# A change to a kernel

A Trainium2 kernel in Tile. Each change is traced through the code before it is run; then its result is given, and at the end why.

## The inputs

From the reference program:

~~~python
kernel_name = 'mk_xattn_seq_d1_seqx_r4_95ed9b'
~~~

The reference program's inputs, by name, type and shape:

~~~text
x: float32 [4, 512, 512]
ctx_2048: float32 [4, 512, 512]
mask_BxS2_bf1: bool [4, 512]
L0_xattn_ln1_w: float32 [512]
L0_xattn_ln1_b: float32 [512]
L0_xattn_q_w: float32 [512, 512]
L0_xattn_q_b: float32 [512]
L0_xattn_k_w: float32 [512, 512]
L0_xattn_k_b: float32 [512]
L0_xattn_v_w: float32 [512, 512]
L0_xattn_v_b: float32 [512]
L0_xattn_cproj_w: float32 [512, 512]
L0_xattn_cproj_b: float32 [512]
L0_xattn_ln2_w: float32 [512]
L0_xattn_ln2_b: float32 [512]
L0_xattn_fc_w: float32 [512, 2048]
L0_xattn_fc_b: float32 [2048]
L0_xattn_proj_w: float32 [2048, 512]
L0_xattn_proj_b: float32 [512]
~~~

## The kernel

This version passes the check below.

~~~python
from contextlib import ExitStack
import numpy as np
import concourse.bass as bass
import concourse.tile as tile
from concourse import mybir
from concourse.bass import ts
from concourse.masks import make_identity
from concourse._compat import with_exitstack
F32 = mybir.dt.float32
U8 = mybir.dt.uint8
AF = mybir.ActivationFunctionType
ALU = mybir.AluOpType
PSUM = bass.MemoryType.PSUM
FMAX = float(np.finfo(np.float32).max)
EPS = 1e-5
P = 128
B, L, D, H = 4, 512, 512, 16
HD = D // H
INNER = 4 * D
NT = L // P
ND = D // P
NG = ND
HG = H // NG
NF = INNER // P
LN1W, LN1B, QB, KB, LN2W, LN2B, FCB = 0, 4, 8, 12, 16, 20, 24
NVEC = 24 + NF
@with_exitstack
def xattn_block(ctx: ExitStack, tc: tile.TileContext, x, enc, mask, q_w, k_w, v_w, c_w, fc_w, p_w, vecs, rows, out):
    nc = tc.nc
    scale = float(np.float32(1.0) / np.sqrt(HD).astype(np.float32))
    const = ctx.enter_context(tc.tile_pool(name="const", bufs=1))
    hpool = ctx.enter_context(tc.tile_pool(name="hidden", bufs=1))
    actp = ctx.enter_context(tc.tile_pool(name="act", bufs=2))
    small = ctx.enter_context(tc.tile_pool(name="small", bufs=4))
    ps_tp = ctx.enter_context(tc.tile_pool(name="ps_tp", bufs=2, space=PSUM))
    ps_acc = ctx.enter_context(tc.tile_pool(name="ps_acc", bufs=3, space=PSUM))
    ident = const.tile([P, P], F32, tag="ident", name="ident")
    make_identity(nc, ident)
    eps = const.tile([P, 1], F32, tag="eps", name="eps")
    nc.vector.memset(eps, EPS)
    vec = const.tile([P, NVEC], F32, tag="vec", name="vec")
    row = const.tile([P, 3, D], F32, tag="row", name="row")
    fcw = const.tile([P, ND, INNER], F32, tag="fcw", name="fcw")
    hid = [hpool.tile([P, NT, D], F32, tag=f"hid{b}", name=f"hid{b}") for b in range(B)]
    turn = [0]
    def evacuate(dst, src):
        turn[0] ^= 1
        if turn[0]:
            nc.vector.tensor_copy(dst, src)
        else:
            nc.scalar.copy(dst, src)
    def ln_stats(b, which):
        mv = small.tile([P, NT, 2], F32, tag="mv", name=f"mv{which}_{b}")
        for t in range(NT):
            st = small.tile([P, 6], F32, tag="st", name=f"st{which}_{b}_{t}")
            nc.vector.bn_stats(st, hid[b][:, t, :])
            nc.vector.bn_aggr(mv[:, t, :], st)
        sd = small.tile([P, NT], F32, tag="sd", name=f"sd{which}_{b}")
        nc.scalar.activation(sd, mv[:, :, 1], AF.Sqrt, bias=eps, scale=1.0)
        rs = small.tile([P, NT], F32, tag="rs", name=f"rs{which}_{b}")
        nc.vector.reciprocal(rs, sd)
        return mv, rs
    def ln_tile(b, t, which, stats, dst):
        mv, rs = stats
        w, bi = (LN1W, LN1B) if which == 1 else (LN2W, LN2B)
        xn = actp.tile([P, D], F32, tag="xn", name=f"xn{which}_{b}_{t}")
        nc.vector.tensor_scalar(xn, hid[b][:, t, :], mv[:, t, 0:1], rs[:, t : t + 1], ALU.subtract, ALU.mult)
        tp = ps_tp.tile([P, ND, P], F32, tag="tp", name=f"tpx{which}_{b}_{t}")
        for d in range(ND):
            nc.tensor.transpose(tp[:, d, :], xn[:, ts(d, P)], ident)
        on_dve = t % 2
        for d in range(ND):
            o = dst[:, d, ts(t, P)]
            wd, bd = vec[:, w + d : w + d + 1], vec[:, bi + d : bi + d + 1]
            if on_dve:
                nc.vector.tensor_scalar(o, tp[:, d, :], wd, bd, ALU.mult, ALU.add)
            else:
                nc.scalar.activation(o, tp[:, d, :], AF.Identity, bias=bd, scale=wd)
        nc.gpsimd.tensor_tensor(hid[b][:, t, :], hid[b][:, t, :], row[:, which, :], ALU.add)
    def act_T(b, which):
        return actp.tile([P, ND, L], F32, tag="actT", name=f"actT{which}_{b}")
    yT = {}
    def ln2_pieces(b):
        state = {}
        def first():
            yT[b] = act_T(b, 2)
            state["st"] = ln_stats(b, 2)
        return [first] + [lambda t=t: ln_tile(b, t, 2, state["st"], yT[b]) for t in range(NT)]
    with ExitStack() as actx:
        wp = actx.enter_context(tc.tile_pool(name="wp", bufs=1))
        kv = actx.enter_context(tc.tile_pool(name="kv", bufs=2))
        raw = actx.enter_context(tc.tile_pool(name="raw", bufs=4))
        one = actx.enter_context(tc.tile_pool(name="one", bufs=1))
        prob = actx.enter_context(tc.tile_pool(name="prob", bufs=8))
        ps_sc = actx.enter_context(tc.tile_pool(name="ps_sc", bufs=3, space=PSUM))
        wq, wk, wv, wc = (wp.tile([P, ND, D], F32, tag=n, name=n) for n in ("wq", "wk", "wv", "wc"))
        m8 = wp.tile([P, B, L], U8, tag="m8", name="m8")
        def load_x(b):
            for t in range(NT):
                nc.sync.dma_start(out=hid[b][:, t, :], in_=x[b, ts(t, P), :])
        encs = {}
        def load_enc(b):
            for t in range(NT):
                e = raw.tile([P, D], F32, tag="enc", name=f"enc_{b}_{t}")
                nc.sync.dma_start(out=e, in_=enc[b, ts(t, P), :])
                encs[b, t] = e
        def load_w(dst, src):
            nc.gpsimd.dma_start(out=dst, in_=src.rearrange("(c p) n -> p c n", p=P))
        load_enc(0)
        nc.sync.dma_start(out=vec, in_=vecs)
        nc.sync.dma_start(out=row, in_=rows[None, :, :].broadcast_to([P, 3, D]))
        load_x(0)
        nc.sync.dma_start(out=m8, in_=mask[None, :, :].broadcast_to([P, B, L]))
        load_w(wv, v_w)
        load_w(wk, k_w)
        load_w(wq, q_w)
        for b in range(1, B):
            load_x(b)
        load_w(wc, c_w)
        load_w(fcw, fc_w)
        S = {}
        def prep_enc(b, t):
            if t == 0:
                S["eT", b] = actp.tile([P, ND, L], F32, tag="actT", name=f"encT_{b}")
                S["V", b] = kv.tile([P, NT, D], F32, tag="V", name=f"V_{b}")
            eT = S["eT", b]
            tp = ps_tp.tile([P, ND, P], F32, tag="tp", name=f"tpe_{b}_{t}")
            for d in range(ND):
                nc.tensor.transpose(tp[:, d, :], encs[b, t][:, ts(d, P)], ident)
            evacuate(eT[:, :, ts(t, P)], tp)
            acc = ps_acc.tile([P, D], F32, tag="acc", name=f"accv_{b}_{t}")
            for d in range(ND):
                nc.tensor.matmul(acc, eT[:, d, ts(t, P)], wv[:, d, :], start=(d == 0), stop=(d == ND - 1))
            nc.vector.tensor_tensor(S["V", b][:, t, :], acc, row[:, 0, :], ALU.add)
        def prep_x(b, t):
            if t == 0:
                S["xT", b] = act_T(b, 1)
                S["st", b] = ln_stats(b, 1)
                mb = kv.tile([P, L], F32, tag="mb", name=f"mb_{b}")
                nc.vector.tensor_scalar(mb, m8[:, b, :], 0.0, FMAX, ALU.is_equal, ALU.mult)
                S["mb", b] = mb
            ln_tile(b, t, 1, S["st", b], S["xT", b])
        def prep_k(b, g):
            kT = kv.tile([P, L], F32, tag="kT", name=f"kT_{b}_{g}")
            acc = ps_acc.tile([P, L], F32, tag="acc", name=f"acck_{b}_{g}")
            for d in range(ND):
                nc.tensor.matmul(acc, wk[:, d, ts(g, P)], S["eT", b][:, d, :], start=(d == 0), stop=(d == ND - 1))
            nc.scalar.activation(kT, acc, AF.Identity, bias=vec[:, KB + g : KB + g + 1], scale=1.0)
            S["kT", b, g] = kT
        def prep_q(b, g):
            qT = kv.tile([P, L], F32, tag="qT", name=f"qT_{b}_{g}")
            acc = ps_acc.tile([P, L], F32, tag="acc", name=f"accq_{b}_{g}")
            for d in range(ND):
                nc.tensor.matmul(acc, wq[:, d, ts(g, P)], S["xT", b][:, d, :], start=(d == 0), stop=(d == ND - 1))
            nc.vector.tensor_scalar(qT, acc, vec[:, QB + g : QB + g + 1], -scale, ALU.add, ALU.mult)
            S["qT", b, g] = qT
        def prep_batch(b):
            return (
                [lambda t=t: prep_enc(b, t) for t in range(NT)]
                + [lambda t=t: prep_x(b, t) for t in range(NT)]
                + [lambda: prep_k(b, 0), lambda: prep_q(b, 0)]
            )
        def softmax(b, g, qt):
            if qt == 0:
                S["sums", b, g] = small.tile([P, NT, HG], F32, tag="sums", name=f"sums_{b}_{g}")
            qT, kT, sums = S["qT", b, g], S["kT", b, g], S["sums", b, g]
            scs = []
            for h in range(HG):
                sc = ps_sc.tile([P, L], F32, tag="sc", name=f"sc_{b}_{g}_{qt}_{h}")
                r = slice(h * HD, (h + 1) * HD)
                nc.tensor.matmul(sc, qT[r, ts(qt, P)], kT[r, :], start=True, stop=True)
                scs.append(sc)
            ps = []
            for h in range(HG):
                s = prob.tile([P, L], F32, tag="s", name=f"s_{b}_{g}_{qt}_{h}")
                mn = small.tile([P, 1], F32, tag="mn", name=f"mn_{b}_{g}_{qt}_{h}")
                nc.vector.tensor_tensor_reduce(
                    out=s, in0=scs[h], in1=S["mb", b], scale=1.0, scalar=FMAX,
                    op0=ALU.add, op1=ALU.min, accum_out=mn,
                )
                nc.scalar.activation(s, s, AF.Exp, bias=mn, scale=-1.0, accum_out=sums[:, qt, h : h + 1])
                ps.append(s)
            return ps
        def attend(b, g, qt, ps):
            if qt == 0:
                S["av", b, g] = ps_acc.tile([P, L], F32, tag="acc", name=f"av_{b}_{g}")
            av, V = S["av", b, g], S["V", b]
            pT = kv.tile([P, HG, NT, P], F32, tag="pT", name=f"pT_{b}_{g}_{qt}")
            for h in range(HG):
                tp = ps_tp.tile([P, NT, P], F32, tag="tp", name=f"tpp_{b}_{g}_{qt}_{h}")
                for c in range(NT):
                    nc.tensor.transpose(tp[:, c, :], ps[h][:, ts(c, P)], ident)
                evacuate(pT[:, h, :, :], tp)
            for c in range(NT):
                for h in range(HG):
                    nc.tensor.matmul(
                        av[h * HD : (h + 1) * HD, ts(qt, P)],
                        V[:, c, g * P + h * HD : g * P + (h + 1) * HD],
                        pT[:, h, c, :],
                        start=(c == 0),
                        stop=(c == NT - 1),
                    )
            if qt == NT - 1:
                normalize(b, g)
        def normalize(b, g):
            if g == 0:
                S["oT", b] = one.tile([P, NG, L], F32, tag="oT", name=f"oT_{b}")
            rs = small.tile([P, NT * HG], F32, tag="rsum", name=f"rsum_{b}_{g}")
            nc.vector.reciprocal(rs, S["sums", b, g].rearrange("p t h -> p (t h)"))
            rr = one.tile([P, NT * HG, HD], F32, tag="rr", name=f"rr_{b}_{g}")
            nc.vector.tensor_copy(rr, rs[:, :, None].broadcast_to([P, NT * HG, HD]))
            rrf = rr.rearrange("p a d -> p (a d)")
            tp = ps_tp.tile([P, NT, P], F32, tag="tp", name=f"tpr_{b}_{g}")
            for t in range(NT):
                nc.tensor.transpose(tp[:, t, :], rrf[:, ts(t, P)], ident)
            rb = one.tile([P, L], F32, tag="rb", name=f"rb_{b}_{g}")
            nc.scalar.copy(rb, tp.rearrange("p t q -> p (t q)"))
            nc.vector.tensor_tensor(S["oT", b][:, g, :], S["av", b, g], rb, ALU.mult)
        def cproj(b, t):
            acc = ps_acc.tile([P, D], F32, tag="acc", name=f"accc_{b}_{t}")
            for g in range(NG):
                nc.tensor.matmul(acc, S["oT", b][:, g, ts(t, P)], wc[:, g, :], start=(g == 0), stop=(g == NG - 1))
            nc.vector.tensor_tensor(hid[b][:, t, :], acc, hid[b][:, t, :], ALU.add)
        for piece in prep_batch(0):
            piece()
        late = []
        pending = None
        for b in range(B):
            for g in range(NG):
                if g == 0 and b + 1 < B:
                    load_enc(b + 1)
                if g + 1 < NG:
                    fill = [lambda b=b, g=g: prep_k(b, g + 1), lambda b=b, g=g: prep_q(b, g + 1)]
                elif b + 1 < B:
                    fill = prep_batch(b + 1)
                else:
                    fill = ln2_pieces(0)
                for qt in range(NT):
                    ps = softmax(b, g, qt)
                    if pending:
                        attend(*pending)
                    pending = (b, g, qt, ps)
                    if qt == 0:
                        fill = late + fill
                        late = []
                    n = -(-len(fill) // (NT - qt))
                    for piece in fill[:n]:
                        piece()
                    fill = fill[n:]
            late = [lambda b=b, t=t: cproj(b, t) for t in range(NT)]
        attend(*pending)
        for piece in late:
            piece()
    mp = ctx.enter_context(tc.tile_pool(name="mlp", bufs=1))
    gp = ctx.enter_context(tc.tile_pool(name="gelu", bufs=2))
    op = ctx.enter_context(tc.tile_pool(name="outs", bufs=3))
    ps_fc = ctx.enter_context(tc.tile_pool(name="ps_fc", bufs=3, space=PSUM))
    pw = mp.tile([P, NF, D], F32, tag="pw", name="pw")
    for i in range(4):
        nc.gpsimd.dma_start(
            out=pw[:, ts(i, NF // 4), :],
            in_=p_w[i * INNER // 4 : (i + 1) * INNER // 4, :].rearrange("(c p) n -> p c n", p=P),
        )
    for b in range(B):
        gT = gp.tile([P, NF, L], F32, tag="gT", name=f"gT_{b}")
        for f in range(NF):
            acc = ps_fc.tile([P, L], F32, tag="fc", name=f"accf_{b}_{f}")
            for d in range(ND):
                nc.tensor.matmul(acc, fcw[:, d, ts(f, P)], yT[b][:, d, :], start=(d == 0), stop=(d == ND - 1))
            nc.scalar.activation(gT[:, f, :], acc, AF.Gelu_apprx_tanh, bias=vec[:, FCB + f : FCB + f + 1], scale=1.0)
        if b + 1 < B:
            for piece in ln2_pieces(b + 1):
                piece()
        for t in range(NT):
            acc = ps_acc.tile([P, D], F32, tag="acc", name=f"accp_{b}_{t}")
            for f in range(NF):
                nc.tensor.matmul(acc, gT[:, f, ts(t, P)], pw[:, f, :], start=(f == 0), stop=(f == NF - 1))
            o = op.tile([P, D], F32, tag="o", name=f"o_{b}_{t}")
            nc.vector.tensor_tensor(o, acc, hid[b][:, t, :], ALU.add)
            nc.sync.dma_start(out=out[b, ts(t, P), :], in_=o)
def kernel(**inputs):
    import concourse.bacc as bacc
    from concourse.bass_utils import run_bass_kernel_spmd
    a = {k.replace("L0_xattn_", ""): np.ascontiguousarray(v) for k, v in inputs.items()}
    def chunks(v):
        return v.reshape(-1, P).T
    arrays = {
        "x": a["x"],
        "enc": a["ctx_2048"],
        "mask": a["mask_BxS2_bf1"].view(np.uint8),
        "q_w": a["q_w"],
        "k_w": a["k_w"],
        "v_w": a["v_w"],
        "c_w": a["cproj_w"],
        "fc_w": a["fc_w"],
        "p_w": a["proj_w"],
        "vecs": np.ascontiguousarray(
            np.concatenate([chunks(a[n]) for n in ("ln1_w", "ln1_b", "q_b", "k_b", "ln2_w", "ln2_b", "fc_b")], axis=1)
        ),
        "rows": np.stack([a["v_b"], a["cproj_b"], a["proj_b"]]),
    }
    arrays = {f"{n}_dram": v for n, v in arrays.items()}
    nc = bacc.Bacc("TRN2", target_bir_lowering=False, num_devices=1)
    args = [
        nc.dram_tensor(n, v.shape, mybir.dt.from_np(v.dtype), kind="ExternalInput").ap() for n, v in arrays.items()
    ]
    args.append(nc.dram_tensor("out_dram", (B, L, D), F32, kind="ExternalOutput").ap())
    with tile.TileContext(nc) as tc:
        xattn_block(tc, *args)
    r = run_bass_kernel_spmd(nc, [arrays], core_ids=[0])
    return r.results[0]["out_dram"]
~~~

## The check

Each version is built for the chip and then run in the instruction-level simulator with its race detector on. The run must end, and the outputs must be finite and agree with the reference within bounds. A version can fail by a data race, a semaphore race, a deadlock, NaN or inf, wrong values, a read of memory that it has not written, or a refusal by the build. The simulator fills memory that was never written with NaN and refuses most reads of bytes that still belong to an earlier tile. Tile gives a tile its slot at its first write; tiles of one tag take their slots in the order in which the code first writes them, while other ready work may be reordered; a deadlock over slots is found when the kernel is built. The race detector takes semaphore waits and drains, with what follows from them, as order. Queue order serves between TensorE's matmuls and transposes, except in the row-tile case below; on another engine it does not order a compute instruction's write after an earlier compute instruction's read, whatever the distance. It also counts as data races, when nothing orders them, two engines on one PSUM bank and 32-partition quadrant, reads included; two matmuls from different row tiles of one tiling mode into one bank and quadrant; and two Pool instructions in which different Q7 cores both read or both write the same 16 partitions, the cores being counted from each operand's start partition. A wait on an engine's compute instruction covers its earlier compute instructions. Most reads of SBUF or PSUM bytes last written under another tensor's name are refused, padding included.

## Change 1, to the kernel above

~~~diff
--- before.py
+++ after.py
@@ -22,277 +22,342 @@
 NG = ND
 HG = H // NG
 NF = INNER // P
+NQ = 4
+FQ = NF // NQ
+NI = P // HD
+NJ = L // HD
 LN1W, LN1B, QB, KB, LN2W, LN2B, FCB = 0, 4, 8, 12, 16, 20, 24
 NVEC = 24 + NF
 @with_exitstack
-def xattn_block(ctx: ExitStack, tc: tile.TileContext, x, enc, mask, q_w, k_w, v_w, c_w, fc_w, p_w, vecs, rows, out):
+def xattn_block(ctx: ExitStack, tc: tile.TileContext, x, encT, mask, q_w, k_w, v_w, c_w, fc_w, p_w, vecs, rows, out):
     nc = tc.nc
     scale = float(np.float32(1.0) / np.sqrt(HD).astype(np.float32))
     const = ctx.enter_context(tc.tile_pool(name="const", bufs=1))
-    hpool = ctx.enter_context(tc.tile_pool(name="hidden", bufs=1))
-    actp = ctx.enter_context(tc.tile_pool(name="act", bufs=2))
+    one = ctx.enter_context(tc.tile_pool(name="one", bufs=1))
+    two = ctx.enter_context(tc.tile_pool(name="two", bufs=2))
+    tiles = ctx.enter_context(tc.tile_pool(name="tiles", bufs=4))
+    hidp = ctx.enter_context(tc.tile_pool(name="hidp", bufs=8))
     small = ctx.enter_context(tc.tile_pool(name="small", bufs=4))
-    ps_tp = ctx.enter_context(tc.tile_pool(name="ps_tp", bufs=2, space=PSUM))
-    ps_acc = ctx.enter_context(tc.tile_pool(name="ps_acc", bufs=3, space=PSUM))
+    ps_big = ctx.enter_context(tc.tile_pool(name="ps_big", bufs=1, space=PSUM))
+    ps_acc = ctx.enter_context(tc.tile_pool(name="ps_acc", bufs=4, space=PSUM))
+    ctx.enter_context(tc.manual_schedule())
     ident = const.tile([P, P], F32, tag="ident", name="ident")
-    make_identity(nc, ident)
-    eps = const.tile([P, 1], F32, tag="eps", name="eps")
-    nc.vector.memset(eps, EPS)
     vec = const.tile([P, NVEC], F32, tag="vec", name="vec")
     row = const.tile([P, 3, D], F32, tag="row", name="row")
-    fcw = const.tile([P, ND, INNER], F32, tag="fcw", name="fcw")
-    hid = [hpool.tile([P, NT, D], F32, tag=f"hid{b}", name=f"hid{b}") for b in range(B)]
-    turn = [0]
-    def evacuate(dst, src):
-        turn[0] ^= 1
-        if turn[0]:
-            nc.vector.tensor_copy(dst, src)
+    m8 = const.tile([P, B, L], U8, tag="m8", name="m8")
+    nhalf = const.tile([P, NT], F32, tag="nhalf", name="nhalf")
+    wq, wk, wv, wc = (const.tile([P, ND, D], F32, tag=n, name=n) for n in ("wq", "wk", "wv", "wc"))
+    S = {}
+    def acc_tile(name):
+        return ps_acc.tile([P, D], F32, tag="acc", name=name)
+    def ln_stat(key, t, src):
+        if t == 0:
+            S["mv", key] = small.tile([P, NT, 2], F32, tag="mv", name=f"mv{key[0]}_{key[1]}")
+        st = small.tile([P, 6], F32, tag="st", name=f"st{key[0]}_{key[1]}_{t}")
+        nc.vector.bn_stats(st, src)
+        nc.vector.bn_aggr(S["mv", key][:, t, :], st)
+    def ln_rs(key):
+        ve = small.tile([P, NT], F32, tag="ve", name=f"ve{key[0]}_{key[1]}")
+        nc.gpsimd.tensor_scalar(ve, S["mv", key][:, :, 1], EPS, 1.0, ALU.add, ALU.mult)
+        rs = small.tile([P, NT], F32, tag="rs", name=f"rs{key[0]}_{key[1]}")
+        nc.gpsimd.tensor_tensor(rs, ve, nhalf, ALU.pow)
+        S["rs", key] = rs
+    def ln_norm(key, t, dst, src):
+        nc.vector.tensor_scalar(
+            dst, src, S["mv", key][:, t, 0:1], S["rs", key][:, t : t + 1], ALU.subtract, ALU.mult
+        )
+    def ln_turn(key, d, xn, dst):
+        w, bi = (LN1W, LN1B) if key[0] == 1 else (LN2W, LN2B)
+        tp = acc_tile(f"tp{key[0]}_{key[1]}_{d}")
+        for t in range(NT):
+            nc.tensor.transpose(tp[:, ts(t, P)], xn[t][:, ts(d, P)], ident)
+        wd, bd = vec[:, w + d : w + d + 1], vec[:, bi + d : bi + d + 1]
+        if d % 2:
+            nc.vector.tensor_scalar(dst[:, d, :], tp, wd, bd, ALU.mult, ALU.add)
         else:
-            nc.scalar.copy(dst, src)
-    def ln_stats(b, which):
-        mv = small.tile([P, NT, 2], F32, tag="mv", name=f"mv{which}_{b}")
-        for t in range(NT):
-            st = small.tile([P, 6], F32, tag="st", name=f"st{which}_{b}_{t}")
-            nc.vector.bn_stats(st, hid[b][:, t, :])
-            nc.vector.bn_aggr(mv[:, t, :], st)
-        sd = small.tile([P, NT], F32, tag="sd", name=f"sd{which}_{b}")
-        nc.scalar.activation(sd, mv[:, :, 1], AF.Sqrt, bias=eps, scale=1.0)
-        rs = small.tile([P, NT], F32, tag="rs", name=f"rs{which}_{b}")
-        nc.vector.reciprocal(rs, sd)
-        return mv, rs
-    def ln_tile(b, t, which, stats, dst):
-        mv, rs = stats
-        w, bi = (LN1W, LN1B) if which == 1 else (LN2W, LN2B)
-        xn = actp.tile([P, D], F32, tag="xn", name=f"xn{which}_{b}_{t}")
-        nc.vector.tensor_scalar(xn, hid[b][:, t, :], mv[:, t, 0:1], rs[:, t : t + 1], ALU.subtract, ALU.mult)
-        tp = ps_tp.tile([P, ND, P], F32, tag="tp", name=f"tpx{which}_{b}_{t}")
+            nc.scalar.activation(dst[:, d, :], tp, AF.Identity, bias=bd, scale=wd)
+    def load_enc(b):
+        S["eT", b] = one.tile([P, ND, L], F32, tag="encT", name=f"encT_{b}")
         for d in range(ND):
-            nc.tensor.transpose(tp[:, d, :], xn[:, ts(d, P)], ident)
-        on_dve = t % 2
+            nc.sync.dma_start(out=S["eT", b][:, d, :], in_=encT[b, ts(d, P), :])
+    def load_x(b):
+        S["xn", b] = [tiles.tile([P, D], F32, tag="xn", name=f"xn1_{b}_{t}") for t in range(NT)]
+        for t in range(NT):
+            nc.sync.dma_start(out=S["xn", b][t], in_=x[b, ts(t, P), :])
+    def ln1(b):
+        xn = S["xn", b]
+        for t in range(NT):
+            ln_stat((1, b), t, xn[t])
+        ln_rs((1, b))
+        for t in range(NT):
+            ln_norm((1, b), t, xn[t], xn[t])
+    def ln1_turn(b, d):
+        if d == 0:
+            S["xT", b] = one.tile([P, ND, L], F32, tag="xT", name=f"xT_{b}")
+        ln_turn((1, b), d, S["xn", b], S["xT", b])
+    def make_mb(b):
+        mb = two.tile([P, L], F32, tag="mb", name=f"mb_{b}")
+        nc.vector.tensor_scalar(mb, m8[:, b, :], 0.0, FMAX, ALU.is_equal, ALU.mult)
+        S["mb", b] = mb
+    def prep_k(b, g):
+        kT = two.tile([P, L], F32, tag="kT", name=f"kT_{b}_{g}")
+        acc = acc_tile(f"acck_{b}_{g}")
         for d in range(ND):
-            o = dst[:, d, ts(t, P)]
-            wd, bd = vec[:, w + d : w + d + 1], vec[:, bi + d : bi + d + 1]
-            if on_dve:
-                nc.vector.tensor_scalar(o, tp[:, d, :], wd, bd, ALU.mult, ALU.add)
-            else:
-                nc.scalar.activation(o, tp[:, d, :], AF.Identity, bias=bd, scale=wd)
-        nc.gpsimd.tensor_tensor(hid[b][:, t, :], hid[b][:, t, :], row[:, which, :], ALU.add)
-    def act_T(b, which):
-        return actp.tile([P, ND, L], F32, tag="actT", name=f"actT{which}_{b}")
-    yT = {}
-    def ln2_pieces(b):
-        state = {}
-        def first():
-            yT[b] = act_T(b, 2)
-            state["st"] = ln_stats(b, 2)
-        return [first] + [lambda t=t: ln_tile(b, t, 2, state["st"], yT[b]) for t in range(NT)]
-    with ExitStack() as actx:
-        wp = actx.enter_context(tc.tile_pool(name="wp", bufs=1))
-        kv = actx.enter_context(tc.tile_pool(name="kv", bufs=2))
-        raw = actx.enter_context(tc.tile_pool(name="raw", bufs=4))
-        one = actx.enter_context(tc.tile_pool(name="one", bufs=1))
-        prob = actx.enter_context(tc.tile_pool(name="prob", bufs=8))
-        ps_sc = actx.enter_context(tc.tile_pool(name="ps_sc", bufs=3, space=PSUM))
-        wq, wk, wv, wc = (wp.tile([P, ND, D], F32, tag=n, name=n) for n in ("wq", "wk", "wv", "wc"))
-        m8 = wp.tile([P, B, L], U8, tag="m8", name="m8")
-        def load_x(b):
-            for t in range(NT):
-                nc.sync.dma_start(out=hid[b][:, t, :], in_=x[b, ts(t, P), :])
-        encs = {}
-        def load_enc(b):
-            for t in range(NT):
-                e = raw.tile([P, D], F32, tag="enc", name=f"enc_{b}_{t}")
-                nc.sync.dma_start(out=e, in_=enc[b, ts(t, P), :])
-                encs[b, t] = e
-        def load_w(dst, src):
-            nc.gpsimd.dma_start(out=dst, in_=src.rearrange("(c p) n -> p c n", p=P))
-        load_enc(0)
-        nc.sync.dma_start(out=vec, in_=vecs)
-        nc.sync.dma_start(out=row, in_=rows[None, :, :].broadcast_to([P, 3, D]))
-        load_x(0)
-        nc.sync.dma_start(out=m8, in_=mask[None, :, :].broadcast_to([P, B, L]))
-        load_w(wv, v_w)
-        load_w(wk, k_w)
-        load_w(wq, q_w)
-        for b in range(1, B):
-            load_x(b)
-        load_w(wc, c_w)
-        load_w(fcw, fc_w)
-        S = {}
-        def prep_enc(b, t):
-            if t == 0:
-                S["eT", b] = actp.tile([P, ND, L], F32, tag="actT", name=f"encT_{b}")
-                S["V", b] = kv.tile([P, NT, D], F32, tag="V", name=f"V_{b}")
-            eT = S["eT", b]
-            tp = ps_tp.tile([P, ND, P], F32, tag="tp", name=f"tpe_{b}_{t}")
+            nc.tensor.matmul(acc, wk[:, d, ts(g, P)], S["eT", b][:, d, :], start=(d == 0), stop=(d == ND - 1))
+        nc.scalar.activation(kT, acc, AF.Identity, bias=vec[:, KB + g : KB + g + 1], scale=1.0)
+        S["kT", b, g] = kT
+    def prep_q(b, g):
+        qT = two.tile([P, L], F32, tag="qT", name=f"qT_{b}_{g}")
+        acc = acc_tile(f"accq_{b}_{g}")
+        for d in range(ND):
+            nc.tensor.matmul(acc, wq[:, d, ts(g, P)], S["xT", b][:, d, :], start=(d == 0), stop=(d == ND - 1))
+        nc.vector.tensor_scalar(qT, acc, vec[:, QB + g : QB + g + 1], -scale, ALU.add, ALU.mult)
+        S["qT", b, g] = qT
+    def prep_v(b, g):
+        vst = two.tile([P, NT, P], F32, tag="vst", name=f"vst_{b}_{g}")
+        acc = acc_tile(f"accv_{b}_{g}")
+        for t in range(NT):
             for d in range(ND):
-                nc.tensor.transpose(tp[:, d, :], encs[b, t][:, ts(d, P)], ident)
-            evacuate(eT[:, :, ts(t, P)], tp)
-            acc = ps_acc.tile([P, D], F32, tag="acc", name=f"accv_{b}_{t}")
-            for d in range(ND):
-                nc.tensor.matmul(acc, eT[:, d, ts(t, P)], wv[:, d, :], start=(d == 0), stop=(d == ND - 1))
-            nc.vector.tensor_tensor(S["V", b][:, t, :], acc, row[:, 0, :], ALU.add)
-        def prep_x(b, t):
-            if t == 0:
-                S["xT", b] = act_T(b, 1)
-                S["st", b] = ln_stats(b, 1)
-                mb = kv.tile([P, L], F32, tag="mb", name=f"mb_{b}")
-                nc.vector.tensor_scalar(mb, m8[:, b, :], 0.0, FMAX, ALU.is_equal, ALU.mult)
-                S["mb", b] = mb
-            ln_tile(b, t, 1, S["st", b], S["xT", b])
-        def prep_k(b, g):
-            kT = kv.tile([P, L], F32, tag="kT", name=f"kT_{b}_{g}")
-            acc = ps_acc.tile([P, L], F32, tag="acc", name=f"acck_{b}_{g}")
-            for d in range(ND):
-                nc.tensor.matmul(acc, wk[:, d, ts(g, P)], S["eT", b][:, d, :], start=(d == 0), stop=(d == ND - 1))
-            nc.scalar.activation(kT, acc, AF.Identity, bias=vec[:, KB + g : KB + g + 1], scale=1.0)
-            S["kT", b, g] = kT
-        def prep_q(b, g):
-            qT = kv.tile([P, L], F32, tag="qT", name=f"qT_{b}_{g}")
-            acc = ps_acc.tile([P, L], F32, tag="acc", name=f"accq_{b}_{g}")
-            for d in range(ND):
-                nc.tensor.matmul(acc, wq[:, d, ts(g, P)], S["xT", b][:, d, :], start=(d == 0), stop=(d == ND - 1))
-            nc.vector.tensor_scalar(qT, acc, vec[:, QB + g : QB + g + 1], -scale, ALU.add, ALU.mult)
-            S["qT", b, g] = qT
-        def prep_batch(b):
-            return (
-                [lambda t=t: prep_enc(b, t) for t in range(NT)]
-                + [lambda t=t: prep_x(b, t) for t in range(NT)]
-                + [lambda: prep_k(b, 0), lambda: prep_q(b, 0)]
+                nc.tensor.matmul(
+                    acc[:, ts(t, P)], S["eT", b][:, d, ts(t, P)], wv[:, d, ts(g, P)],
+                    start=(d == 0), stop=(d == ND - 1),
+                )
+        bias = row[:, 0, ts(g, P)]
+        nc.vector.tensor_tensor(
+            vst, acc.rearrange("p (t f) -> p t f", t=NT), bias[:, None, :].broadcast_to([P, NT, P]), ALU.add
+        )
+        vr = two.tile([P, NT, NI, P], F32, tag="vr", name=f"vr_{b}_{g}")
+        for i in range(NI):
+            for j in range(NI):
+                nc.sync.dma_start(out=vr[ts(i, HD), :, j, :], in_=vst[ts(j, HD), :, :])
+        S["vr", b, g] = vr.rearrange("p t j f -> p (t j) f")
+    def scores(b, g, qt):
+        if qt == 0:
+            S["sums", b, g] = small.tile([P, NT, HG], F32, tag="sums", name=f"sums_{b}_{g}")
+        qT, kT, sums = S["qT", b, g], S["kT", b, g], S["sums", b, g]
+        sc = ps_big.tile([P, HG, L], F32, tag="big", name=f"sc_{b}_{g}_{qt}")
+        for h in range(HG):
+            r = slice(h * HD, (h + 1) * HD)
+            nc.tensor.matmul(sc[:, h, :], qT[r, ts(qt, P)], kT[r, :], start=True, stop=True)
+        ps = []
+        for h in range(HG):
+            s = tiles.tile([P, L], F32, tag="s", name=f"s_{b}_{g}_{qt}_{h}")
+            mn = small.tile([P, 1], F32, tag="mn", name=f"mn_{b}_{g}_{qt}_{h}")
+            nc.vector.tensor_tensor_reduce(
+                out=s, in0=sc[:, h, :], in1=S["mb", b], scale=1.0, scalar=FMAX,
+                op0=ALU.add, op1=ALU.min, accum_out=mn,
             )
-        def softmax(b, g, qt):
-            if qt == 0:
-                S["sums", b, g] = small.tile([P, NT, HG], F32, tag="sums", name=f"sums_{b}_{g}")
-            qT, kT, sums = S["qT", b, g], S["kT", b, g], S["sums", b, g]
-            scs = []
-            for h in range(HG):
-                sc = ps_sc.tile([P, L], F32, tag="sc", name=f"sc_{b}_{g}_{qt}_{h}")
-                r = slice(h * HD, (h + 1) * HD)
-                nc.tensor.matmul(sc, qT[r, ts(qt, P)], kT[r, :], start=True, stop=True)
-                scs.append(sc)
-            ps = []
-            for h in range(HG):
-                s = prob.tile([P, L], F32, tag="s", name=f"s_{b}_{g}_{qt}_{h}")
-                mn = small.tile([P, 1], F32, tag="mn", name=f"mn_{b}_{g}_{qt}_{h}")
-                nc.vector.tensor_tensor_reduce(
-                    out=s, in0=scs[h], in1=S["mb", b], scale=1.0, scalar=FMAX,
-                    op0=ALU.add, op1=ALU.min, accum_out=mn,
-                )
-                nc.scalar.activation(s, s, AF.Exp, bias=mn, scale=-1.0, accum_out=sums[:, qt, h : h + 1])
-                ps.append(s)
-            return ps
-        def attend(b, g, qt, ps):
-            if qt == 0:
-                S["av", b, g] = ps_acc.tile([P, L], F32, tag="acc", name=f"av_{b}_{g}")
-            av, V = S["av", b, g], S["V", b]
-            pT = kv.tile([P, HG, NT, P], F32, tag="pT", name=f"pT_{b}_{g}_{qt}")
-            for h in range(HG):
-                tp = ps_tp.tile([P, NT, P], F32, tag="tp", name=f"tpp_{b}_{g}_{qt}_{h}")
-                for c in range(NT):
-                    nc.tensor.transpose(tp[:, c, :], ps[h][:, ts(c, P)], ident)
-                evacuate(pT[:, h, :, :], tp)
-            for c in range(NT):
+            nc.scalar.activation(s, s, AF.Exp, bias=mn, scale=-1.0, accum_out=sums[:, qt, h : h + 1])
+            ps.append(s)
+        S["ps", b, g, qt] = ps
+    def turn(b, g, qt):
+        if qt == 0:
+            S["pT", b, g] = one.tile([P, HG, NT, L], F32, tag="pT", name=f"pT_{b}_{g}")
+        for h in range(HG):
+            nc.vector.transpose(S["pT", b, g][:, h, qt, :], S["ps", b, g, qt][h])
+    def attend(b, g):
+        if g == 0:
+            S["oT", b] = one.tile([P, NG, L], F32, tag="oT", name=f"oT_{b}")
+        rs = small.tile([P, NT * HG], F32, tag="rsum", name=f"rsum_{b}_{g}")
+        nc.vector.reciprocal(rs, S["sums", b, g].rearrange("p t h -> p (t h)"))
+        rr = one.tile([P, NT * HG, HD], F32, tag="rr", name=f"rr_{b}_{g}")
+        nc.vector.tensor_copy(rr, rs[:, :, None].broadcast_to([P, NT * HG, HD]))
+        rrf = rr.rearrange("p a d -> p (a d)")
+        tp = acc_tile(f"tpr_{b}_{g}")
+        for t in range(NT):
+            nc.tensor.transpose(tp[:, ts(t, P)], rrf[:, ts(t, P)], ident)
+        rb = one.tile([P, L], F32, tag="rb", name=f"rb_{b}_{g}")
+        nc.scalar.copy(rb, tp)
+        vr, pT = S["vr", b, g], S["pT", b, g]
+        av = ps_big.tile([P, NI, L], F32, tag="big", name=f"av_{b}_{g}")
+        for j in range(NJ):
+            for i in range(NI):
                 for h in range(HG):
                     nc.tensor.matmul(
-                        av[h * HD : (h + 1) * HD, ts(qt, P)],
-                        V[:, c, g * P + h * HD : g * P + (h + 1) * HD],
-                        pT[:, h, c, :],
-                        start=(c == 0),
-                        stop=(c == NT - 1),
+                        av[ts(h, HD), i, :P].rearrange("p (t q) -> p t q", t=NT),
+                        vr[ts(i, HD), j, ts(h, HD)],
+                        pT[ts(i, HD), h, :, ts(j, HD)],
+                        start=(j == 0), stop=(j == NJ - 1),
                     )
-            if qt == NT - 1:
-                normalize(b, g)
-        def normalize(b, g):
-            if g == 0:
-                S["oT", b] = one.tile([P, NG, L], F32, tag="oT", name=f"oT_{b}")
-            rs = small.tile([P, NT * HG], F32, tag="rsum", name=f"rsum_{b}_{g}")
-            nc.vector.reciprocal(rs, S["sums", b, g].rearrange("p t h -> p (t h)"))
-            rr = one.tile([P, NT * HG, HD], F32, tag="rr", name=f"rr_{b}_{g}")
-            nc.vector.tensor_copy(rr, rs[:, :, None].broadcast_to([P, NT * HG, HD]))
-            rrf = rr.rearrange("p a d -> p (a d)")
-            tp = ps_tp.tile([P, NT, P], F32, tag="tp", name=f"tpr_{b}_{g}")
-            for t in range(NT):
-                nc.tensor.transpose(tp[:, t, :], rrf[:, ts(t, P)], ident)
-            rb = one.tile([P, L], F32, tag="rb", name=f"rb_{b}_{g}")
-            nc.scalar.copy(rb, tp.rearrange("p t q -> p (t q)"))
-            nc.vector.tensor_tensor(S["oT", b][:, g, :], S["av", b, g], rb, ALU.mult)
-        def cproj(b, t):
-            acc = ps_acc.tile([P, D], F32, tag="acc", name=f"accc_{b}_{t}")
-            for g in range(NG):
-                nc.tensor.matmul(acc, S["oT", b][:, g, ts(t, P)], wc[:, g, :], start=(g == 0), stop=(g == NG - 1))
-            nc.vector.tensor_tensor(hid[b][:, t, :], acc, hid[b][:, t, :], ALU.add)
-        for piece in prep_batch(0):
-            piece()
-        late = []
-        pending = None
-        for b in range(B):
-            for g in range(NG):
-                if g == 0 and b + 1 < B:
-                    load_enc(b + 1)
-                if g + 1 < NG:
-                    fill = [lambda b=b, g=g: prep_k(b, g + 1), lambda b=b, g=g: prep_q(b, g + 1)]
-                elif b + 1 < B:
-                    fill = prep_batch(b + 1)
+        for i in range(NI):
+            o = S["oT", b][:, g, :].rearrange("p (t i q) -> p i t q", t=NT, i=NI)[:, i]
+            r = rb.rearrange("p (t i q) -> p i t q", t=NT, i=NI)[:, i]
+            nc.vector.tensor_tensor(o, av[:, i, :P].rearrange("p (t q) -> p t q", t=NT), r, ALU.mult)
+    def load_hid(b):
+        S["hid", b] = [hidp.tile([P, D], F32, tag="hid", name=f"hid_{b}_{t}") for t in range(NT)]
+        for t in range(NT):
+            nc.sync.dma_start(out=S["hid", b][t], in_=x[b, ts(t, P), :])
+            nc.gpsimd.tensor_tensor(S["hid", b][t], S["hid", b][t], row[:, 1, :], ALU.add)
+    def cproj(b, t):
+        acc = acc_tile(f"accc_{b}_{t}")
+        for g in range(NG):
+            nc.tensor.matmul(acc, S["oT", b][:, g, ts(t, P)], wc[:, g, :], start=(g == 0), stop=(g == NG - 1))
+        h = S["hid", b][t]
+        nc.vector.tensor_tensor(h, acc, h, ALU.add)
+        ln_stat((2, b), t, h)
+    def ln2(b):
+        ln_rs((2, b))
+        S["yn", b] = [tiles.tile([P, D], F32, tag="xn", name=f"xn2_{b}_{t}") for t in range(NT)]
+        for t in range(NT):
+            h = S["hid", b][t]
+            ln_norm((2, b), t, S["yn", b][t], h)
+            nc.gpsimd.tensor_tensor(h, h, row[:, 2, :], ALU.add)
+    def ln2_turn(b, d):
+        if d == 0:
+            S["yT", b] = one.tile([P, ND, L], F32, tag="yT", name=f"yT_{b}")
+        ln_turn((2, b), d, S["yn", b], S["yT", b])
+    def load_fc(b, f):
+        S["fw", b, f] = tiles.tile([P, ND, P], F32, tag="fw", name=f"fw_{b}_{f}")
+        nc.sync.dma_start(out=S["fw", b, f], in_=fc_w[:, f, :, :])
+    def load_p(b, f):
+        S["pw", b, f] = tiles.tile([P, D], F32, tag="pw", name=f"pw_{b}_{f}")
+        nc.sync.dma_start(out=S["pw", b, f], in_=p_w[ts(f, P), :])
+    def fc(b, f):
+        q, k = divmod(f, FQ)
+        if f == 0:
+            for e in range(3):
+                load_fc(b, e)
+        if f + 3 < NF:
+            load_fc(b, f + 3)
+        if k == 0:
+            S["gT", b, q] = two.tile([P, FQ, L], F32, tag="gT", name=f"gT_{b}_{q}")
+        acc = acc_tile(f"accf_{b}_{f}")
+        for d in range(ND):
+            nc.tensor.matmul(acc, S["fw", b, f][:, d, :], S["yT", b][:, d, :], start=(d == 0), stop=(d == ND - 1))
+        nc.scalar.activation(
+            S["gT", b, q][:, k, :], acc, AF.Gelu_apprx_tanh, bias=vec[:, FCB + f : FCB + f + 1], scale=1.0
+        )
+    def load_ps(b, q):
+        for k in range(FQ):
+            load_p(b, q * FQ + k)
+    def proj(b, q, t):
+        acc = acc_tile(f"accp_{b}_{q}_{t}")
+        for k in range(FQ):
+            nc.tensor.matmul(
+                acc, S["gT", b, q][:, k, ts(t, P)], S["pw", b, q * FQ + k], start=(k == 0), stop=(k == FQ - 1)
+            )
+        h = S["hid", b][t]
+        nc.vector.tensor_tensor(h, acc, h, ALU.add)
+        if q == NQ - 1:
+            nc.sync.dma_start(out=out[b, ts(t, P), :], in_=h)
+    CHAIN, TURN = 3.4, 0.5
+    def A(b, g):
+        return [
+            (CHAIN, lambda: prep_k(b, g)),
+            (CHAIN, lambda: prep_q(b, g)),
+            (CHAIN, lambda: prep_v(b, g)),
+        ]
+    def C(b):
+        return [(CHAIN, lambda t=t: cproj(b, t)) for t in range(NT)]
+    def turns1(b):
+        return [(TURN, lambda d=d: ln1_turn(b, d)) for d in range(ND)]
+    def turns2(b):
+        return [(TURN, lambda d=d: ln2_turn(b, d)) for d in range(ND)]
+    def FC(b, q):
+        return [(CHAIN, lambda f=f: fc(b, f)) for f in range(q * FQ, (q + 1) * FQ)]
+    def PJ(b, q):
+        return [(0.0, lambda: load_ps(b, q))] + [(CHAIN, lambda t=t: proj(b, q, t)) for t in range(NT)]
+    def do(fn):
+        return [(0.0, fn)]
+    def run(work, budget=None):
+        spent = 0.0
+        while work and (budget is None or spent + work[0][0] / 2 <= budget):
+            cost, fn = work.pop(0)
+            fn()
+            spent += cost
+    nc.sync.dma_start(out=vec, in_=vecs)
+    load_enc(0)
+    nc.scalar.dma_start(out=wk, in_=k_w)
+    load_x(0)
+    nc.scalar.dma_start(out=wv, in_=v_w)
+    nc.sync.dma_start(out=row, in_=rows[None, :, :].broadcast_to([P, 3, D]))
+    nc.scalar.dma_start(out=wq, in_=q_w)
+    nc.sync.dma_start(out=m8, in_=mask[None, :, :].broadcast_to([P, B, L]))
+    nc.scalar.dma_start(out=wc, in_=c_w)
+    make_identity(nc, ident)
+    nc.gpsimd.memset(nhalf, -0.5)
+    prep_k(0, 0)
+    ln1(0)
+    prep_v(0, 0)
+    run(turns1(0))
+    make_mb(0)
+    prep_q(0, 0)
+    for b in range(B):
+        last = b == B - 1
+        for g in range(NG):
+            if g < NG - 1:
+                nxt = A(b, g + 1)
+            else:
+                nxt = [] if last else A(b + 1, 0)
+            if b == 0:
+                pre, post = nxt[:2], nxt[2:]
+                if g == NG - 1:
+                    pre = do(lambda: make_mb(1)) + turns1(1) + pre
+            elif g == 0:
+                pre = PJ(b - 2, 3) if b > 1 else nxt[:2]
+                post = C(b - 1) + do(lambda: ln2(b - 1)) + (nxt if b > 1 else nxt[2:]) + turns2(b - 1)
+            elif g == 1:
+                pre = FC(b - 1, 0)
+                post = nxt + FC(b - 1, 1)
+                pre, post = pre[:3], pre[3:] + post
+            elif g == 2:
+                pre = PJ(b - 1, 0)
+                post = nxt + FC(b - 1, 2)
+                pre, post = pre[:4], pre[4:] + post
+            else:
+                pre = PJ(b - 1, 1)
+                post = [] if last else do(lambda: make_mb(b + 1)) + turns1(b + 1)
+                post += FC(b - 1, 3) + nxt + PJ(b - 1, 2)
+                pre, post = pre[:4], pre[4:] + post
+            if g == 2 and not last:
+                post += do(lambda: load_x(b + 1)) + do(lambda: load_enc(b + 1)) + do(lambda: ln1(b + 1))
+            product = b or g
+            if not product:
+                pre, post = [], pre + post
+            share = sum(c for c, _ in post) / NT
+            for qt in range(NT):
+                scores(b, g, qt)
+                if qt == 0 and product:
+                    run(pre)
+                    attend(*((b, g - 1) if g else (b - 1, NG - 1)))
+                    turn(b, g, 0)
+                    if g == 0:
+                        load_hid(b - 1)
+                    run(post, share)
                 else:
-                    fill = ln2_pieces(0)
-                for qt in range(NT):
-                    ps = softmax(b, g, qt)
-                    if pending:
-                        attend(*pending)
-                    pending = (b, g, qt, ps)
-                    if qt == 0:
-                        fill = late + fill
-                        late = []
-                    n = -(-len(fill) // (NT - qt))
-                    for piece in fill[:n]:
-                        piece()
-                    fill = fill[n:]
-            late = [lambda b=b, t=t: cproj(b, t) for t in range(NT)]
-        attend(*pending)
-        for piece in late:
-            piece()
-    mp = ctx.enter_context(tc.tile_pool(name="mlp", bufs=1))
-    gp = ctx.enter_context(tc.tile_pool(name="gelu", bufs=2))
-    op = ctx.enter_context(tc.tile_pool(name="outs", bufs=3))
-    ps_fc = ctx.enter_context(tc.tile_pool(name="ps_fc", bufs=3, space=PSUM))
-    pw = mp.tile([P, NF, D], F32, tag="pw", name="pw")
-    for i in range(4):
-        nc.gpsimd.dma_start(
-            out=pw[:, ts(i, NF // 4), :],
-            in_=p_w[i * INNER // 4 : (i + 1) * INNER // 4, :].rearrange("(c p) n -> p c n", p=P),
-        )
-    for b in range(B):
-        gT = gp.tile([P, NF, L], F32, tag="gT", name=f"gT_{b}")
-        for f in range(NF):
-            acc = ps_fc.tile([P, L], F32, tag="fc", name=f"accf_{b}_{f}")
-            for d in range(ND):
-                nc.tensor.matmul(acc, fcw[:, d, ts(f, P)], yT[b][:, d, :], start=(d == 0), stop=(d == ND - 1))
-            nc.scalar.activation(gT[:, f, :], acc, AF.Gelu_apprx_tanh, bias=vec[:, FCB + f : FCB + f + 1], scale=1.0)
-        if b + 1 < B:
-            for piece in ln2_pieces(b + 1):
-                piece()
-        for t in range(NT):
-            acc = ps_acc.tile([P, D], F32, tag="acc", name=f"accp_{b}_{t}")
-            for f in range(NF):
-                nc.tensor.matmul(acc, gT[:, f, ts(t, P)], pw[:, f, :], start=(f == 0), stop=(f == NF - 1))
-            o = op.tile([P, D], F32, tag="o", name=f"o_{b}_{t}")
-            nc.vector.tensor_tensor(o, acc, hid[b][:, t, :], ALU.add)
-            nc.sync.dma_start(out=out[b, ts(t, P), :], in_=o)
+                    run(post, share / 2)
+                    turn(b, g, qt)
+                    run(post, share / 2)
+            run(post)
+    b = B - 1
+    attend(b, NG - 1)
+    load_hid(b)
+    run(C(b))
+    ln2(b)
+    run(PJ(b - 1, 3))
+    run(turns2(b))
+    run(FC(b, 0))
+    for q in range(NQ):
+        if q + 1 < NQ:
+            run(FC(b, q + 1))
+        run(PJ(b, q))
 def kernel(**inputs):
     import concourse.bacc as bacc
     from concourse.bass_utils import run_bass_kernel_spmd
     a = {k.replace("L0_xattn_", ""): np.ascontiguousarray(v) for k, v in inputs.items()}
     def chunks(v):
         return v.reshape(-1, P).T
+    def by_partition(w):
+        return np.ascontiguousarray(w.reshape(-1, P, w.shape[1]).transpose(1, 0, 2))
     arrays = {
         "x": a["x"],
-        "enc": a["ctx_2048"],
+        "encT": np.ascontiguousarray(a["ctx_2048"].transpose(0, 2, 1)),
         "mask": a["mask_BxS2_bf1"].view(np.uint8),
-        "q_w": a["q_w"],
-        "k_w": a["k_w"],
-        "v_w": a["v_w"],
-        "c_w": a["cproj_w"],
-        "fc_w": a["fc_w"],
+        "q_w": by_partition(a["q_w"]),
+        "k_w": by_partition(a["k_w"]),
+        "v_w": by_partition(a["v_w"]),
+        "c_w": by_partition(a["cproj_w"]),
+        "fc_w": np.ascontiguousarray(a["fc_w"].reshape(ND, P, NF, P).transpose(1, 2, 0, 3)),
         "p_w": a["proj_w"],
         "vecs": np.ascontiguousarray(
             np.concatenate([chunks(a[n]) for n in ("ln1_w", "ln1_b", "q_b", "k_b", "ln2_w", "ln2_b", "fc_b")], axis=1)
~~~

### Trace

1. Diff hunks, in order.
 - Constants: NQ=4, FQ=4, NI=4, NJ=16.
 - Pools: `one`(1), `two`(2), `tiles`(4), `hidp`(8), `small`(4); PSUM `ps_big`(1) and `ps_acc`(4); `tc.manual_schedule()`.
 - Layer norm: the ACT Sqrt becomes GpSimd add and `ALU.pow` with `nhalf`; normalisation is in place for ln1; the transposes go to `acc` tiles.
 - `load_enc`: encT arrives transposed from the host.
 - `prep_v`: V per group, then 16 SBUF-to-SBUF DMAs into `vr`.
 - `scores`: one four-bank `sc`. `turn`: DVE transpose into `pT`. `attend`: 32x32 tiled matmuls into `av`.
 - `load_hid`, `cproj`, `ln2`, `fc`, `proj`: x is reloaded, MLP weights are streamed, the projection is in quarters.
 - The driver loop with `pre`/`post`, and the host layouts.

2. PSUM. `sc` is [P,4,512] fp32, 8 KiB, so 4 banks; `av` shares tag `big`. `acc` is 2 KiB times 4, so 4 banks. The total is 8, exactly the 16 KiB per partition.

3. SBUF in bytes.
 - const: 512+160+6144+2048+32+32768 = 41664.
 - `one`: encT, xT, oT, yT 8192 each, pT 32768, rr and rb 2048 each = 69632.
 - `two`: (mb, kT, qT, vst 2048 each, vr 8192, gT 8192) times 2 = 49152.
 - `tiles`: 4 tags times 2048 times 4 = 32768. `hidp`: 16384. `small`: 288 times 4 = 1152.
 - Sum: 210752, against about 212992 usable. The old attention phase: const 39616, hidden 32768, act 20480, small 1152, wp 34816, kv 45056, raw 8192, one 12288, prob 16384, also 210752. It fits equally.

4. Does the DVE transpose give what `attend` expects? The Trainium skill's VectorE page says it transposes 32x32 blocks independently. So `pT[32i+k, h, qt, 32j+q]` is `s[32i+q, 32j+k]`: partition block i holds key k of block j for query qt*128+32i+q. The moving operand `pT[ts(i, HD), h, :, ts(j, HD)]` is [32,4,32]: 32 keys by 128 queries. The stationary `vr[ts(i, HD), j, ts(h, HD)]` must be V at keys 32j..32j+31. `vr[ts(i), t, j', :] = vst[ts(j'), t, :]` holds token t*128+32j'+k, and the flattened index t*4+j' is j. It agrees, for example j=0 (t=0, j'=0), j=6 (t=1, j'=2), j=15 (t=3, j'=3). The output column (t,q) of bank i is query t*128+32i+q, which `"p (t i q) -> p i t q"` at i names. Values agree.

5. Do row tiles collide in PSUM? In `attend`, row tile i writes only `av[..., i, :P]`, bank i, and head h only quadrant h. Sixteen groups are open at once, each alone in its bank and quadrant, so `start=(j == 0)` clears nobody else's bits. In `scores`, row tile h writes only bank h. Between `sc` and `av` stand DVE reads, which the slot release waits for. Lhs and rhs both start at partition 32i; the output starts at 32h. No pair of row tiles shares a bank and quadrant.

6. `prep_v` puts four groups in one bank: t=0 finishes its four d before t=1 starts. A later start clears bits, not data, and no finished group accumulates again. The same holds for the transposes. Closed.

7. Reads of unwritten bytes: only `av[:, i, :P]` is read, all of it written. `vr` has every (i, j) pair filled. oT has g=0..3 written before `C(b)`: attend(b,3) runs in block (b+1,0) before `post`. `sums` entries are all written by the four `scores` before `attend`.

8. Slot deadlock in written order. It is enough that each reuse has its old readers already written.
 - `s` (4): scores writes four; `turn` reads all four before the next `scores`. At qt=0, attend(previous) lies between and touches no new s.
 - `pT` (1): attend(b,g-1) precedes turn(b,g,0).
 - `big` (1): sc(b,g,0) is read within `scores`, before av; av is read within `attend`, before sc(b,g,1).
 - `vr` (2): vr(0,2) is made in post of (0,1) after attend(0,0). vr(1,1) comes in post of (1,0) after attend(0,3). Good.
 - `kT`/`qT` (2): kT(0,2) is made during (0,1) after all scores of (0,0).
 - `encT` (1): load_enc(b+1) is appended after nxt=A(b,3), the last reader of eT(b). `xT` (1): turns1(b+1) in (b,3) is after prep_q(b,3) in (b,2).
 - `xn` (4): ln2(b-1) in (b,0) follows turns1(b) in (b-1,3); load_x(b+1) in (b,2) follows turns2(b-1) in (b,0).
 - `oT` (1): C(b-1) in (b,0), attend(b,0) in (b,1).

9. MLP slots.
 - `gT` (2): FC(0,0), FC(0,1) in (1,1). In (1,2), `pre[:4]` is the load and three projections; the fourth heads `post`, before FC(0,2) takes gT(0,0)'s slot. In (1,3) PJ(0,1) ends before FC(0,3). PJ(0,3) is `pre` of (2,0). In the tail PJ(2,3) comes before FC(3,0), then FC(3,1), PJ(3,0), FC(3,2) and so on.
 - `fw` (4): at f=0 four loads; at f=1 load 4 waits for fc(0), already written. The last load is f=12's tile 15.
 - `pw` (4): one PJ ends before the next load_ps.
 - `yT` (1): FC(b-2,3) in (b-1,3) precedes turns2(b-1). `hid` (8): batches b-2 and b-1 live at once; PJ(b-2,3) is before load_hid(b-1).
 No backward wait is found.

10. Closures: `do(lambda: ln2(b - 1))` binds b late, but `run(post)` empties the list inside the same g iteration. `A(b, g)` binds its own arguments. First trip (0,0): product is 0, so `turn(0,0,0)` runs in the else branch. Last trip: nxt is empty and post is FC(2,3)+PJ(2,2). `run` with a small share merely leaves work for later.

11. Layer norm. ve = (var+eps)*1, rs = ve^(-0.5) with `nhalf` filled with -0.5. All operands are SBUF and start at partition 0, so Q7 core counts match. The Trainium skill does not say whether GpSimd takes pow; that is the remaining legality doubt. The residual: x+cproj_b, plus attention, statistics, then proj_b added after `ln_norm` reads h. Same sum as before, with quarter projections added in fp32.

12. Host layouts: fc_w becomes [p, f, d, m], so `fw[:, d, :]` is W[128d+p, 128f+m]. `by_partition` gives [p, c, n]. encT[b, feature, token] fits `eT[:, d, :]`. DVE ops start at partition 0, so no quadrant mixing. Each DVE instruction has at most one PSUM tensor input.

13. Order: engine and DMA dependencies are tracked tile accesses; the 16 vr DMAs each write a distinct region, and PE reads after them. A PE wait covers earlier matmuls. No hand-written semaphore appears.

14. Weighing: the riskiest new access is the tiled accumulation into `av`, closed by row tile i owning bank i in `av[ts(h, HD), i, :P]`. GpSimd pow and the unseen body of `manual_schedule` remain unproved, without a printed fault. Forecast: the version passes.

Verdict before the run: it passes the check (chance of passing: 83 in 100).

### Result

The version passed the check. It also gave the right result on a Trainium2 chip.

## Why change 1 passed

A near version deadlocked:

~~~text
DeadlockException: Deadlock detected!
Tile hid_3_2_8162 (needed by I-8168, InstDMACopy from kernel.py::191) is waiting for a slot of tag 'hid' of pool 'hidp' (bufs=6); all of that tag's slots are held by hid_2_0_6222, hid_2_1_6223, hid_2_2_6224, hid_2_3_6225, hid_3_0_8160, hid_3_1_8161.
If the tiles on a line above must be live at the same time, raise bufs= for their tag or give some of them another tag.
  line 375, in kernel: with tile.TileContext(nc) as tc:
~~~

From that version to this one:

~~~diff
--- before.py
+++ after.py
@@ -37,5 +37,5 @@
     two = ctx.enter_context(tc.tile_pool(name="two", bufs=2))
     tiles = ctx.enter_context(tc.tile_pool(name="tiles", bufs=4))
-    hidp = ctx.enter_context(tc.tile_pool(name="hidp", bufs=6))
+    hidp = ctx.enter_context(tc.tile_pool(name="hidp", bufs=8))
     small = ctx.enter_context(tc.tile_pool(name="small", bufs=4))
     ps_big = ctx.enter_context(tc.tile_pool(name="ps_big", bufs=1, space=PSUM))
@@ -129,8 +129,6 @@
         vr = two.tile([P, NT, NI, P], F32, tag="vr", name=f"vr_{b}_{g}")
         for i in range(NI):
-            for t in range(NT):
-                nc.sync.dma_start(
-                    out=vr[ts(i, HD), t, :, :], in_=vst[:, t, :].rearrange("(j k) f -> k j f", k=HD)
-                )
+            for j in range(NI):
+                nc.sync.dma_start(out=vr[ts(i, HD), :, j, :], in_=vst[ts(j, HD), :, :])
         S["vr", b, g] = vr.rearrange("p t j f -> p (t j) f")
     def scores(b, g, qt):
~~~

The place most likely to break was the `hid` slots in the tail. There `load_hid(b)` for batch 3 comes before `run(PJ(b - 1, 3))`. Only that later piece makes the last reads of batch 2's four tiles: the final adds, and the stores under `if q == NQ - 1`. So 4 + 4 = 8 tiles must be live, and `bufs=8` holds exactly that.

The near version had `bufs=6`. Its message names the holders: `hid_2_0` to `hid_2_3`, `hid_3_0` and `hid_3_1`, six in all, with `hid_3_2` waiting. A release needs `proj(2, 3, t)`, written after the load. The batch 2 stores are also on `nc.sync`, behind the waiting load. Likely the code order under `manual_schedule()` keeps that load ahead; the builder's body is not printed. The rule comes from the message: tiles that must be live together need as many slots.

Inside the loop the same load is harmless. For b above 1, `pre = PJ(b - 2, 3)` runs before `load_hid(b - 1)`, so only four tiles are live. At b = 1 no earlier batch exists.

The tiled sums stay apart because row tile i writes only bank i: `av[ts(h, HD), i, :P]`.

The trace in hindsight. The forecast was right. Step 9 decided the slots but misplaced the tight spot. Its "batches b-2 and b-1 live at once" is false: by its own next clause PJ(b-2,3) comes first, leaving four live tiles. The eight live tiles, batches 2 and 3, occur only in the tail, which step 9 never checked for `hid`. Step 10's "post is FC(2,3)+PJ(2,2)" is false: `pre[4:] + post` puts the last projection of PJ(2,1) first. The byte sums in step 3 recount to 210752 for both kernels. Step 11 left GpSimd pow open, and step 14 the unseen `manual_schedule` body; the passing check and the right result on the chip settle both for this kernel.

To carry over. When a change lets one batch's load overtake the previous batch's last reader, count the live tiles of that tag in the tail separately from the loop, and compare the larger count with `bufs`.
